# A change to a kernel

A Trainium2 kernel in raw Bass. Each change is traced through the code before it is run; then its result is given, and at the end why.

## The inputs

From the reference program:

~~~python
kernel_name = 'mk_xattn_ffn_d2_seqx_r8_54e696'
~~~

The reference program's inputs, by name, type and shape:

~~~text
x: float32 [32, 128, 128]
ctx_1024: float32 [32, 128, 128]
L0_xattn_w_q: float32 [128, 128]
L0_xattn_b_q: float32 [128]
L0_xattn_w_k: float32 [128, 128]
L0_xattn_b_k: float32 [128]
L0_xattn_w_v: float32 [128, 128]
L0_xattn_b_v: float32 [128]
L0_xattn_w_o: float32 [128, 128]
L0_xattn_b_o: float32 [128]
L0_ffn_gate_w: float32 [8, 128]
L0_ffn_expert_w: float32 [8, 128, 128]
L1_xattn_Wq: float32 [128, 128]
L1_xattn_bq: float32 [128]
L1_xattn_Wk: float32 [128, 128]
L1_xattn_bk: float32 [128]
L1_xattn_Wv: float32 [128, 128]
L1_xattn_bv: float32 [128]
L1_xattn_Wo: float32 [128, 128]
L1_xattn_bo: float32 [128]
L1_ffn_router_w: float32 [128, 8]
L1_ffn_gate_proj: float32 [8, 128, 352]
L1_ffn_up_proj: float32 [8, 128, 352]
L1_ffn_down_proj: float32 [8, 352, 128]
~~~

## The kernel

This version passes the check below. Parts that the changes do not touch are left out, as marked.

~~~python
from contextlib import ExitStack
import concourse.bass as bass
from concourse import mybir
ALU = mybir.AluOpType
ACT = mybir.ActivationFunctionType
AX_X = mybir.AxisListType.X
F32 = mybir.dt.float32
BF16 = mybir.dt.bfloat16
FP16 = mybir.dt.float16
I32 = mybir.dt.int32
B = 32
T = 128
D = 128
H = 16
DH = D // H
G = 4
NG = B // G
GT = G * T
VW = DH + 1
H2 = H // 2
RUNS = ((0, 0, 3), (3, 0, 2), (5, 0, 1))
K_RUNS = ((0, 0, 3), (3, 1, 2), (5, 2, 1))
PROD = 6 * DH
HALF = 64
AHEAD = 3
QK_BUFS = 3
QK_IN = 16 * 2 * 2 * len(RUNS)
STORED = 16
C4 = 4
NC = H // C4
E = 8
F = 352
FCH = ((0, 128), (128, 128), (256, 96))
SLOTS = 2 * B + E
# ... lines 35 to 40 stand in the diff
    return max(count, 0) if isinstance(count, int) else count
class Group:
    def __init__(self, turn, p):
        self.turn, self.p, self.n = turn, p, turn * 2 + p
    def after(self):
        return Group(self.turn, 1) if self.p == 0 else Group(self.turn + 1, 0)
    def before(self):
        return Group(self.turn, 0) if self.p == 1 else Group(self.turn - 1, 1)
class Seq:
    def __init__(self, g, b):
        self.g, self.b, self.m, self.p, self.turn = g, b, g.n * G + b, b % 2, g.n * (G // 2) + b // 2
    def ahead(self, k):
        if 0 <= self.b + k < G:
            return Seq(self.g, self.b + k)
        return Seq(self.g.after(), self.b + k - G) if k > 0 else Seq(self.g.before(), self.b + k + G)
def all_groups(eng, body, count=NG):
    for n in range(count):
        body(Group(n // 2, n % 2))
def middle_groups(eng, body, count=NG):
    for n in range(1, count - 1):
        body(Group(n // 2, n % 2))
def seq(n):
    return 0 <= n < B
class Batch:
    def __init__(self, i, start, count):
        self.i, self.p, self.start, self.count, self.last = i, i % ROWS, start, count, start + count - 1
        self.halves = count // G
        self.halves_before = start // G
        self.sent_before = 0
    def applies(self, b):
        return self.last + 5 + b // G
    def turns(self, h):
        return self.last + 6 + h
    def scores(self):
        return self.last + 5 + self.halves
    def counts(self):
        return self.scores() + 2
    def moves(self, b):
        return self.counts() + 1 + b
def batches(counts):
    out, start, sent = [], 0, [0] * ROWS
    for i, c in enumerate(counts):
        out.append(Batch(i, start, c))
        out[i].sent_before = sent[i % ROWS]
        sent[i % ROWS] += SENT * c
        start += c
    return out
SENT = 16 * 2
# ... lines 89 to 94 stand in the diff
LAST_TILES = Group(NQ // 2 - 1, 1)
class Stage:
    def __init__(self, sync, tensor, scalar, vector, gpsimd):
        self.sync, self.tensor, self.scalar, self.vector, self.gpsimd = sync, tensor, scalar, vector, gpsimd
def build(nc, a, out):
    ctx = ExitStack()
    in_use = []
    def sem(name):
        in_use.append(nc.alloc_semaphore(name=name))
        return in_use[-1]
    def clear_semaphores():
        nc.clear_and_free_semaphores(in_use)
        nc.all_engine_barrier()
        in_use.clear()
    def scratch(name, shape, dt):
        return nc.dram_tensor(name, shape, dt, kind="Internal").ap()
    with ctx:
        def sb(name, shape, dt=F32, to=ctx):
            return to.enter_context(nc.sbuf_tensor(name, shape, dt))
        banks = ctx.enter_context(nc.psum_tensor("bank", [128, 8 * 512], F32))
# ... lines 115 to 122 stand in the diff
        ident4h = sb("ident4h", [128, 4, HALF], BF16)
        future_h = sb("future_h", [128, 2, 128], BF16)
        earlier_tokens = sb("earlier_tokens", [128, 128], BF16)
        all_tokens = sb("all_tokens", [128, 128], BF16)
        tile_no_i, tile_no = sb("tile_no_i", [128, SLOTS], I32), sb("tile_no", [128, SLOTS])
        wq = [sb(f"wq{l}", [128, D]) for l in range(2)]
        wk = [sb(f"wk{l}", [128, D]) for l in range(2)]
        wv = [sb(f"wv{l}", [128, D]) for l in range(2)]
        wo = [sb(f"wo{l}", [128, D]) for l in range(2)]
        bq = [sb(f"bq{l}", [128, 1]) for l in range(2)]
        bk = [sb(f"bk{l}", [128, 1]) for l in range(2)]
        bv = [sb(f"bv{l}", [128, D]) for l in range(2)]
        bo = [sb(f"bo{l}", [128, D]) for l in range(2)]
        expert0_w = sb("expert0_w", [128, E, D])
        gate0_w = sb("gate0_w", [128, E])
        x_res = sb("x_res", [128, B, D])
        minus_half, minus_one, epsilon = (sb(k, [128, G]) for k in ("minus_half", "minus_one", "epsilon"))
# ... lines 140 to 146 stand in the diff
        weights_in = nc.alloc_semaphore(name="weights_in")
        pick = sb("pick", [128, H2, T], BF16)
        attn = ExitStack()
        qq = [sb(f"qq{p}", [128, H2, GT], BF16, attn) for p in range(QK_BUFS)]
        kk = [sb(f"kk{p}", [128, H2, GT], BF16, attn) for p in range(QK_BUFS)]
        values = [sb(f"values{l}", [128, B, H, VW], to=attn) for l in range(2)]
        early_in = [nc.alloc_semaphore(name=f"early_in{l}") for l in range(2)]
        def load_side(eng, l, g, side, signal):
            tile, src, runs = (qq, q_parts[g], RUNS) if side == "q" else (kk, k_parts[l][g], K_RUNS)
            for slot, part, count in runs:
                by_half = src[part:part + count].rearrange("c d (a i) t -> a (c d) i t", a=2)
                for s in range(2):
                    row = s * HALF + slot * DH
                    eng.dma_start(tile[g % QK_BUFS][row:row + count * DH], by_half[s]).then_inc(signal, 16)
        def store_parts(eng, to, tile, signal):
            eng.dma_start(to.rearrange("c d h t -> (d h) c t"), tile[:]).then_inc(signal, 16)
        def prepare():
            loaded, zeroed = sem("p_loaded"), sem("p_zeroed")
            turned, kept, made, counted = sem("p_turned"), sem("p_kept"), sem("p_made"), sem("p_counted")
            picked, halved = sem("p_picked"), sem("p_halved")
            with ExitStack() as own, nc.Block() as block:
                w_raw = [sb(f"w_raw{i}", [128, D], to=own) for i in range(4)]
                qk_raw = [sb(f"qk_raw{i}", [128, D], to=own) for i in range(2)]
                e_raw = sb("e_raw", [128, E, D], to=own)
                g_raw = sb("g_raw", [E, D], to=own)
                loads = [(w_raw[i][:], a[n]) for i, n in enumerate(
                    ("L0_xattn_w_q", "L0_xattn_w_k", "L0_xattn_w_v", "L0_xattn_w_o"))]
                loads += [(g_raw[:], a["L0_ffn_gate_w"]),
                          (e_raw[:], a["L0_ffn_expert_w"].rearrange("e f h -> f e h")),
                          (qk_raw[0][:], a["L1_xattn_Wq"]), (qk_raw[1][:], a["L1_xattn_Wk"]),
                          (wv[1][:], a["L1_xattn_Wv"]), (wo[1][:], a["L1_xattn_Wo"])]
                for l, pre in enumerate(("L0_xattn_b_", "L1_xattn_b")):
                    loads += [(bq[l][:], a[pre + "q"].rearrange("(h d) -> d h", d=DH)),
                              (bk[l][:], a[pre + "k"].rearrange("(h d) -> d h", d=DH)),
                              (bv[l][:], a[pre + "v"].partition_broadcast(128)),
                              (bo[l][:], a[pre + "o"].partition_broadcast(128))]
                @block.sync
                def _(sp):
                    for to, src in loads:
                        sp.dma_start(to, src, allow_slow_non_contiguous=True).then_inc(loaded, 16)
                    sp.wait_ge(loaded, 16 * len(loads))
                    sp.wait_ge(made, 4)
                    for a in range(2):
                        to = slice(a * HALF, (a + 1) * HALF)
                        for k in range(2):
                            of = slice(k * HALF, (k + 1) * HALF)
                            sp.dma_start(future_h[to, k, :], future[of, :]).then_inc(halved, 16)
                        sp.dma_start(ident4h[to, :, :], ident4[0:HALF, :, 0:HALF]).then_inc(halved, 16)
                    sp.wait_ge(halved, 96)
                @block.gpsimd
                def _(pool):
                    pool.memset(ident[:], 0.0).then_inc(zeroed, 1)
                    pool.memset(ident4[:], 0.0).then_inc(zeroed, 1)
                    pool.memset(future[:], 0.0).then_inc(zeroed, 1)
                    pool.memset(pick[:], 0.0).then_inc(zeroed, 1)
                    pool.memset(earlier_tokens[:], 1.0).then_inc(zeroed, 1)
                    pool.memset(all_tokens[:], 1.0)
                    pool.iota(tile_no_i[:], pattern=[[1, SLOTS]], base=0, channel_multiplier=0).then_inc(counted, 1)
                    pool.memset(minus_half[:], -0.5).then_inc(made, 1)
# ... lines 206 to 219 stand in the diff
                                       pattern=[[0, 4], [-1, 128]], channel_multiplier=1).then_inc(made, 1)
                    pool.affine_select(out=future[:], in_=future[:], compare_op=ALU.is_ge, fill=NEG, base=0,
                                       pattern=[[1, 128]], channel_multiplier=-1).then_inc(made, 1)
                    pool.affine_select(out=earlier_tokens[:], in_=earlier_tokens[:], compare_op=ALU.is_gt, fill=0.0,
                                       base=0, pattern=[[1, 128]], channel_multiplier=-1)
                    for i in range(4):
                        if i:
                            pool.wait_ge(picked, i)
                        pool.affine_select(out=pick[:], in_=pick[:], compare_op=ALU.not_equal, fill=1.0,
                                           base=-(i // 2 * HALF + i % 2 * H2), pattern=[[-1, H2], [0, T]],
                                           channel_multiplier=1).then_inc(picked, 1)
                    for l in range(2):
                        pool.memset(values[l][:, :, :, DH:VW], 1.0)
                @block.tensor
                def _(pe):
                    pe.wait_ge(loaded, 16 * len(loads))
                    pe.wait_ge(made, 4)
                    for i in range(4):
                        pe.transpose(bank[0][:, i * D:(i + 1) * D], w_raw[i][:], ident[:])
                    for e in range(E):
                        pe.transpose(bank[1 + e // 4][:, e % 4 * D:(e % 4 + 1) * D], e_raw[:, e, :], ident[:])
                    pe.transpose(bank[3][:, 0:E], g_raw[:], ident[0:E, 0:E]).then_inc(turned, 1)
                @block.vector
                def _(dve):
                    dve.wait_ge(counted, 1)
                    dve.tensor_copy(tile_no[:], tile_no_i[:])
                    dve.wait_ge(loaded, 16 * len(loads))
                    for i, w in enumerate((wq, wk)):
                        dve.tensor_copy(w[1][:].rearrange("p (d h) -> p d h", d=DH),
                                        qk_raw[i][:].rearrange("p (h d) -> p d h", d=DH))
                    dve.wait_ge(turned, 1)
                    for i, w in enumerate((wq, wk)):
                        dve.tensor_copy(w[0][:].rearrange("p (d h) -> p d h", d=DH),
                                        bank[0][:, i * D:(i + 1) * D].rearrange("p (h d) -> p d h", d=DH))
                    for i, w in enumerate((wv, wo)):
                        dve.tensor_copy(w[0][:], bank[0][:, (i + 2) * D:(i + 3) * D])
                    for c in range(2):
                        dve.tensor_copy(expert0_w[:, 4 * c:4 * c + 4, :], bank[1 + c][:].rearrange("p (e d) -> p e d", e=4))
                    dve.tensor_copy(gate0_w[:], bank[3][:, 0:E]).then_inc(kept, 1)
        def row_stats(dve, g, src, ln):
            for t in range(G):
                last = dve.bn_stats(ln.stats[g.p][:, t, :], src[:, t, :])
            last.then_inc(ln.stats_s, 1)
            dve.wait_ge(ln.stats_s, g.n + 1)
            dve.wait_ge(ln.shift_s, earlier(g.n - 1))
            dve.memset(dve_cell[:], 0.0)
            for t in range(G):
                last = dve.bn_aggr(ln.mv[g.p][:, t, :], ln.stats[g.p][:, t, :])
            last.then_inc(ln.mv_s, 1)
        def row_rstd(pool, g, ln):
            pool.wait_ge(ln.mv_s, g.n + 1)
            pool.tensor_tensor(ln.veps[g.p][:], ln.mv[g.p][:, :, 1], epsilon[:], ALU.add).then_inc(ln.veps_s, 1)
            pool.wait_ge(ln.xn_s, earlier(g.n - 1))
            pool.tensor_tensor(ln.minus[g.p][:], ln.mv[g.p][:, :, 0], minus_one[:], ALU.mult)
            pool.wait_ge(ln.veps_s, g.n + 1)
            pool.tensor_tensor(ln.rstd[g.p][:], ln.veps[g.p][:], minus_half[:], ALU.pow).then_inc(ln.rstd_s, 1)
            pool.wait_ge(ln.rstd_s, g.n + 1)
            pool.tensor_tensor(ln.shift[g.p][:], ln.minus[g.p][:], ln.rstd[g.p][:], ALU.mult).then_inc(ln.shift_s, 1)
        def row_apply(act, g, src, ln):
            act.wait_ge(ln.shift_s, g.n + 1)
            for t in range(G):
                last = act.activation(ln.xn[g.p][:, t, :], src[:, t, :], ACT.Identity, scale=ln.rstd[g.p][:, t:t + 1],
                                      bias=ln.shift[g.p][:, t:t + 1])
            last.then_inc(ln.xn_s, 1)
        class Norm:
            def __init__(self, name, own):
                two = lambda k, shape: [sb(f"{name}_{k}{p}", shape, to=own) for p in range(2)]
                self.stats, self.mv = two("stats", [128, G, 6]), two("mv", [128, G, 2])
                self.veps, self.minus, self.rstd, self.shift = (two(k, [128, G]) for k in ("veps", "minus", "rstd", "shift"))
                self.xn = two("xn", [128, G, D])
                self.stats_s, self.mv_s, self.veps_s, self.rstd_s, self.shift_s, self.xn_s = (
# ... lines 291 to 293 left out
        def project():
# ... lines 295 to 300 left out
            with ExitStack() as own, nc.Block() as block:
                two = lambda k, shape, dt=F32: [sb(f"pj_{k}{p}", shape, dt, own) for p in range(2)]
                ln = Norm("pj_ln", own)
                c_g, c_t, x_t = two("c", [128, G, D]), two("ct", [128, GT]), two("xt", [128, GT])
                parts = [[sb(f"pj_parts{p}{i}", [128, 3, GT], BF16, own) for i in range(3)] for p in range(2)]
                rest = [sb(f"pj_rest{i}", [128, GT], to=own) for i in range(3)]
# ... lines 307 to 313 left out
                def _(sp):
# ... lines 315 to 319 left out
                    def store(g):
                        for i, (_, _, to) in enumerate(items):
                            sp.wait_ge(part2, g.n * 3 + i + 1)
                            store_parts(sp, to[g.n], parts[g.p][i], kq_out[g.p][i])
# ... lines 324 to 408 left out
                def _(dve):
# ... lines 410 to 419 left out
                    def keep_values(g):
                        for l in range(2):
                            dve.wait_ge(v_ps, g.n * 2 + l + 1)
                            dve.tensor_tensor(
                                values[l][:, g.n * G:(g.n + 1) * G, :, 0:DH],
                                v_bank[l][:].rearrange("t (b h d) -> t b h d", b=G, d=DH),
                                bv[l][:].unsqueeze(1).broadcast_to([128, G, D]).rearrange("t b (h d) -> t b h d", d=DH),
# ... lines 427 to 436 left out
                def _(pool):
# ... lines 438 to 442 left out
                    def bias(g):
                        pool.wait_ge(ln.xn_s, g.n + 1)
                        pool.tensor_tensor(x_of(g), x_of(g), bo[0][:].unsqueeze(1).broadcast_to([128, G, D]), ALU.add)
# ... lines 446 to 454 left out
        def attention(l, own):
# ... lines 456 to 464 left out
            PAIRS = NC // 2
            ST = 2 if causal else 3
            END = B + 3
            neg_max = [sb(f"nm{l}{p}", [128, H], to=own) for p in range(2)]
            max_parts = [sb(f"mp{l}{p}", [128, 2, HALF], BF16, own) for p in range(2)]
            max_t = [sb(f"mt{l}{p}", [128, T], BF16, own) for p in range(3)]
            probs_pair = [sb(f"pr{l}{u}", [128, 2 * C4 * T], to=own) for u in range(PAIRS)]
            probs = [probs_pair[c // 2][:, c % 2 * C4 * T:(c % 2 + 1) * C4 * T] for c in range(NC)]
            o_t = [sb(f"ot{l}{p}", [128, C4 * T], to=own) for p in range(2)]
            rec = [sb(f"rc{l}{p}", [128, H], to=own) for p in range(2)]
            o_n = [sb(f"on{l}{p}", [128, D], to=own) for p in range(2)]
            o_nt = [sb(f"ont{l}{p}", [128, T], to=own) for p in range(2)]
# ... lines 477 to 479 left out
            if causal:
# ... lines 481 to 487 left out
                new = lambda name, shape, dt=F32: sb(f"rr{name}", shape, dt, own)
                row = [new(f"row{p}", [128, 2, BMAX, ROW]) for p in range(ROWS)]
# ... lines 490 to 497 left out
                place, place_i = new("place", [128, 2, BMAX]), [new(f"pli{p}", [128, 2, BMAX], I32) for p in range(ROWS)]
                free, base = new("free", [128, E]), new("base", [128, E])
                count, tiles, first, value = (new(k, [128, E]) for k in ("count", "tiles", "first", "value"))
# ... lines 501 to 521 left out
            def on_tensor(pe):
                def hide(pair, of):
                    for turn in range(2):
                        for a in range(2):
                            to = pair[a].rearrange("p (j c) -> p j c", c=T)
                            pe.matmul(to[:, :, half(turn, HALF)], of[half(a, HALF), turn, :], ident4h[half(a, HALF), :, :],
# ... lines 528 to 550 left out
                def scores_t(n, u):
# ... lines 552 to 556 left out
                    to = [st_bank[(k + a) % ST] for a in range(2)]
                    for j in range(C4):
                        for a in range(2):
                            pe.matmul(to[a][:, j * T:(j + 1) * T], kk[buf][half(a, PROD), u * C4 + j, t],
                                      qq[buf][half(a, PROD), u * C4 + j, t], start=True, stop=False, skip_group_check=True)
                        for a in range(2):
                            mm = pe.matmul(to[a][:, j * T:(j + 1) * T], pick[half(a, HALF), u * C4 + j, :],
                                           max_t[n % 3][half(a, HALF), :], start=False, stop=True, skip_group_check=True)
                    mm.then_inc(st_ps, 1)
                def mix(n, c):
# ... lines 567 to 574 left out
                    for j in range(C4):
                        mm = pe.matmul(o_bank[32 * j:32 * j + VW, c * T:(c + 1) * T],
                                       values[l][:, n, c % 2 * H2 + c // 2 * C4 + j, :], probs[c][:, j * T:(j + 1) * T],
                                       start=True, stop=True)
                    mm.then_inc(pv_s, 1)
                def turn_output(n):
                    pe.wait_ge(ot_s, n + 1)
                    pe.wait_ge(norm_s, n)
                    for c in range(NC):
                        to = c % 2 * PAIRS + c // 2
                        mm = pe.transpose(ot_bank[:, to * T:(to + 1) * T], o_t[n % 2][:, c * T:(c + 1) * T], ident[:])
# ... lines 586 to 607 left out
                def count_tokens(bt):
# ... lines 609 to 612 left out
                    for b in range(bt.count):
                        mm = pe.matmul(r_bank[:, (b + 1) * E:(bt.count + 1) * E].rearrange("t (b e) -> t b e", e=E),
                                       all_tokens[:], of[:, b:b + 1, :].broadcast_to([128, bt.count - b, E]),
# ... lines 616 to 728 left out
            def on_vector(dve):
# ... lines 730 to 741 left out
                def normalise(n):
# ... lines 743 to 747 left out
                    dve.tensor_tensor(o_n[n % 2][:].rearrange("q (h d) -> q h d", d=DH), view[:, :, 0:DH],
                                      rec[n % 2][:].unsqueeze(2).broadcast_to([128, H, DH]), ALU.mult
# ... lines 750 to 770 left out
                def of_batch(bt):
                    some, shape = slice(0, bt.count), [128, bt.count, E]
                    return some, shape, r_bank[:, 0:bt.count * E].rearrange("t (b e) -> t b e", e=E), (
                        lambda x: x[:, some].unsqueeze(2).broadcast_to(shape))
                def choose(bt, part):
                    some, shape, sc, wide = of_batch(bt)
                    ranks = rank[:, 0, :].unsqueeze(1).broadcast_to(shape)
# ... lines 778 to 796 left out
                def locate(bt, part):
                    some, shape, before, wide = of_batch(bt)
                    hots, hp = hot[:, :, some], hot_pos[:, :, some]
                    if part == 0:
                        dve.wait_ge(count_ps, bt.i + 1)
                        step(dve.tensor_tensor(pos[:, some], before, free[:].unsqueeze(1).broadcast_to(shape), ALU.add))
                        dve.tensor_tensor(free[:], free[:], r_bank[:, bt.count * E:(bt.count + 1) * E], ALU.add)
                        step(dve.tensor_tensor(hp, hots, pos[:, some].unsqueeze(1).broadcast_to([128, 2, bt.count, E]),
# ... lines 805 to 814 left out
                def list_tiles():
                    step(dve.tensor_tensor(count[:], free[:], base[:], ALU.subtract))
                    step(dve.scalar_tensor_tensor(
                        out=more[:], in0=tile_no[:, 0:B].unsqueeze(1).broadcast_to([128, E, B]), scalar=float(T),
                        in1=count[:].unsqueeze(2).broadcast_to([128, E, B]), op0=ALU.mult, op1=ALU.is_lt))
# ... lines 820 to 828 left out
                    step(dve.tensor_tensor(first[:], last_tile[:], tiles[:], ALU.subtract))
                    step(dve.scalar_tensor_tensor(out=value[:], in0=first[:], scalar=-float(T), in1=base[:],
                                                  op0=ALU.mult, op1=ALU.add))
                    step(dve.tensor_tensor(jump[:, 0:E - 1], value[:, 1:E], value[:, 0:E - 1], ALU.subtract))
                    step(dve.tensor_scalar(jump[:, E - 1:E], value[:, E - 1:E], -1.0, float(E * LIST - 2 * B * T),
                                           ALU.mult, ALU.add))
                    step(dve.tensor_tensor(passed[:], tile_no[:].unsqueeze(2).broadcast_to([128, SLOTS, E]),
                                           last_tile[:].unsqueeze(1).broadcast_to([128, SLOTS, E]), ALU.is_ge))
                    step(dve.tensor_reduce(expert[:], passed[:], AX_X, ALU.add))
                    step(dve.tensor_scalar(expert[:], expert[:], float(E - 1), None, ALU.min))
                    step(dve.tensor_copy(tile_expert[:], expert[:]))
                    step(dve.tensor_tensor(passed[:], passed[:], jump[:].unsqueeze(1).broadcast_to([128, SLOTS, E]), ALU.mult))
                    step(dve.tensor_reduce(expert[:], passed[:], AX_X, ALU.add))
                    step(dve.scalar_tensor_tensor(out=expert[:], in0=tile_no[:], scalar=float(T), in1=expert[:],
                                                  op0=ALU.mult, op1=ALU.add))
                    dve.tensor_copy(tile_row[:], expert[:]).then_inc(listed_s, 1)
                if causal:
                    for c in both:
                        dve.memset(both[c][:], 0.0).then_inc(no_s, 1)
                    dve.tensor_scalar(free[:], tile_no[:, 0:E], float(LIST), None, ALU.mult)
                    dve.tensor_scalar(base[:], tile_no[:, 0:E], float(LIST), None, ALU.mult).then_inc(no_s, 1)
                    dve.wait_ge(no_s, len(both) + 1)
                for n in range(-AHEAD, END):
                    if seq(n - 3):
                        add(n - 3)
                    if seq(n + AHEAD):
                        reduce_pair(n + AHEAD, 0)
                    if causal and seq(n + 2):
                        low(n + 2)
                    if seq(n - 2):
                        normalise(n - 2)
                    for bt in BATCHES if causal else ():
                        if n == bt.applies(0):
                            deviation(bt)
                        if n == bt.scores() + 1:
                            choose(bt, 1)
                        if n == bt.counts():
                            locate(bt, 0)
                    if seq(n + AHEAD):
                        reduce_pair(n + AHEAD, 1)
                    if n == -1:
                        dve.wait_ge(max_s, AHEAD * PAIRS)
                        dve.memset(o_bank[:], 0.0).then_inc(zero_s, 1)
                    if causal and seq(n - 4):
                        aggregate(n - 4)
                    if causal and seq(n - 3):
                        stats(n - 3)
                    for bt in BATCHES if causal else ():
                        if n == bt.scores():
                            choose(bt, 0)
                        if n == bt.scores() + 1:
                            choose(bt, 2)
                        if n == bt.counts():
                            locate(bt, 1)
                if causal:
                    list_tiles()
            def on_gpsimd(pool):
                def mask(n, u):
                    pool.wait_ge(exp_s, n * NC + 2 * u + 2)
                    pool.affine_select(out=probs_pair[u][:], in_=probs_pair[u][:], compare_op=ALU.is_ge, fill=0.0, base=0,
                                       pattern=[[0, 2 * C4], [1, T]], channel_multiplier=-1).then_inc(masked_s, 1)
                def split(n):
                    high_half, low_half, of = halves_of_maxima(n)
                    pool.wait_ge(max_s, (n + 1) * PAIRS)
                    pool.wait_ge(mt_ps, earlier(n - 1))
                    pool.tensor_copy(high_half, of).then_inc(hi_s, 1)
                    pool.wait_ge(hi_s, n + 1)
                    pool.tensor_tensor(low_half, of, high_half, ALU.subtract).then_inc(split_s, 1)
                def power(bt):
                    some = slice(bt.start, bt.start + bt.count)
                    pool.wait_ge(mv_s, bt.start + bt.count)
                    pool.tensor_tensor(veps[:, some], mv[:, some, 1], epsilon[:], ALU.add).then_inc(veps_s, 1)
                    pool.wait_ge(veps_s, bt.i + 1)
                    pool.tensor_tensor(rstd[:, some], veps[:, some], minus_half[:], ALU.pow).then_inc(power_s, 1)
                def tag(bt):
                    pool.wait_ge(moved[bt.p], bt.sent_before)
                    pool.iota(row[bt.p][:, :, 0:bt.count, D + 1:ROW].bitcast(I32), pattern=[[1, 2], [2, bt.count], [1, 1]],
# ... lines 906 to 911 stand in the diff
                        pool.wait_ge(tagged, bt.i + 1)
                    pool.indirect_dma_start(
                        sorted_in[:], bass.IndirectOffsetOnAxis(ap=place_i[bt.p][:, k, b:b + 1], axis=0),
                        row[bt.p][:, k, b, :], None).then_inc(moved[bt.p], 16)
                def moves(n, k):
                    for bt in BATCHES if causal else ():
                        for b in range(bt.count):
                            if n == bt.moves(b):
                                move(bt, b, k)
                for p in range(2):
                    pool.memset(max_parts[p][:], 0.0).then_inc(cleared, 1)
                pool.wait_ge(cleared, 2)
                for n in range(-AHEAD, END):
                    for bt in BATCHES if causal else ():
                        if n == bt.applies(0):
                            power(bt)
                    if causal and seq(n):
                        mask(n, 0)
                    if not causal and seq(n + 2):
                        split(n + 2)
                    moves(n, 0)
                    if causal and seq(n):
                        mask(n, 1)
                    moves(n, 1)
                    for bt in BATCHES if causal else ():
                        if n == bt.turns(0):
                            tag(bt)
            stage = Stage(on_sync, on_tensor, on_scalar, on_vector, on_gpsimd)
            if causal:
                stage.banks_read = ((max_s, B * PAIRS), (exp_s, B * NC), (ot_s, B), (norm_s, B), (y_s, B), (weighed_s, len(BATCHES)))
                stage.listed = listed_s
                stage.rows_moved = [(moved[p], sum(SENT * bt.count for bt in BATCHES if bt.p == p)) for p in range(ROWS)]
            return stage
# ... lines 945 to 951 stand in the diff
            q_turned, q_kept, q_ps = s("q_turned"), s("q_kept"), s("q_ps")
            part0, rest0, part1, part2 = s("part0"), s("rest0"), s("part1"), s("part2")
            with ExitStack() as own, nc.Block() as block:
                two = lambda name, shape, dt=F32: [sb(f"e0{name}{p}", shape, dt, own) for p in range(2)]
                ln, q_ln = Norm("e0_ln", own), Norm("e0_qln", own)
                xn_t, q_t = (two(k, [128, G * D]) for k in ("xt", "qt"))
                top, best = two("top", [128, G]), two("best", [128, G])
                tie, ranked = two("tie", [128, G, E]), two("rk", [128, G, E])
# ... lines 960 to 965 stand in the diff
                    return x_res[:, g.n * G:(g.n + 1) * G, :]
                def x_flat(g):
                    return x_of(g).rearrange("t g d -> t (g d)")
                @block.sync
                def _(sp):
                    def store_queries(g):
                        sp.wait_ge(part2, g.n + 1)
                        store_parts(sp, q_parts[g.n], parts[g.p], q_out[g.p])
                    def early(g):
                        sp.wait_ge(q_out[g % 2], STORED * (g // 2 + 1))
                        load_side(sp, 1, g, "q", early_in[1])
                    def load_weights():
                        sp.dma_start(router_w[:], a["L1_ffn_router_w"]).then_inc(weights_in, 16)
                        sp.dma_start(gate_w[:], a["L1_ffn_gate_proj"].rearrange("e d f -> d e f")).then_inc(weights_in, 16)
                        sp.dma_start(up_w[:], a["L1_ffn_up_proj"].rearrange("e d f -> d e f")).then_inc(weights_in, 16)
# ... lines 981 to 1001 stand in the diff
                        pool.wait_ge(ln.xn_s, g.n + 1)
                        pool.wait_ge(q_ln.xn_s, earlier(g.n - 1))
                        pool.tensor_tensor(x_flat(g), x_flat(g), ln.xn[g.p][:].rearrange("t g d -> t (g d)"), ALU.add
                                           ).then_inc(sum_s, 1)
                    def cut(g):
                        pool.wait_ge(part1, g.n + 1)
                        pool.tensor_tensor(parts[g.p][:, 2, :], rest[:], parts[g.p][:, 1, :], ALU.subtract).then_inc(part2, 1)
                    def bias(g):
                        pool.wait_ge(q_ln.xn_s, g.n + 1)
                        pool.tensor_tensor(x_of(g), x_of(g), bo[1][:].unsqueeze(1).broadcast_to([128, G, D]), ALU.add)
                    row_rstd(pool, FIRST, ln)
# ... lines 1013 to 1018 stand in the diff
                        row_rstd(pool, g.before(), q_ln)
                        if not last:
                            add_rows(g.after())
                        cut(g.before())
                        bias(g.before())
                    middle_groups(pool, body)
                    body(LAST, last=True)
                    row_rstd(pool, LAST, q_ln)
                    cut(LAST)
                    bias(LAST)
                @block.vector
                def _(dve):
                    def stats(g):
                        row_stats(dve, g, x_of(g), ln)
                    def route(g):
                        view, p = sc_bank[:, 0:G * E].rearrange("t (g e) -> t g e", e=E), g.p
                        dve.wait_ge(sc_ps, g.n + 1)
                        dve.tensor_reduce(top[p][:], view, AX_X, ALU.max).then_inc(top_s, 1)
                        dve.wait_ge(top_s, g.n + 1)
                        dve.tensor_tensor(tie[p][:], view, top[p][:].unsqueeze(2).broadcast_to([128, G, E]), ALU.is_ge
                                          ).then_inc(tie_s, 1)
                        dve.wait_ge(tie_s, g.n + 1)
                        dve.tensor_tensor(ranked[p][:], tie[p][:], rank[:], ALU.mult).then_inc(rank_s, 1)
                        dve.wait_ge(rank_s, g.n + 1)
                        dve.tensor_reduce(best[p][:], ranked[p][:], AX_X, ALU.max).then_inc(best_s, 1)
                        dve.wait_ge(best_s, g.n + 1)
                        dve.wait_ge(hot_ps, earlier((g.n - 1) * E))
                        dve.tensor_tensor(hot[p][:], ranked[p][:], best[p][:].unsqueeze(2).broadcast_to([128, G, E]),
                                          ALU.is_equal).then_inc(hot_s, 1)
                    def choose(g, e):
                        dve.wait_ge(hot_ps, g.n * E + e + 1)
                        dve.wait_ge(y_ps, earlier(g.n * E + e - 1))
                        dve.tensor_tensor(chosen[e % 2][:], hot_bank[e % 2][:], xn_t[g.p][:], ALU.mult).then_inc(chosen_s, 1)
                    def add(g):
                        dve.wait_ge(z_ps, g.n + 1)
                        dve.wait_ge(sum_s, g.n + 1)
                        dve.tensor_tensor(x_flat(g), z_bank[:], x_flat(g), ALU.add).then_inc(z_s, 1)
                    def query_stats(g):
                        dve.wait_ge(z_s, g.n + 1)
                        row_stats(dve, g, x_of(g), q_ln)
                    def query_rest(g):
                        dve.wait_ge(part0, g.n + 1)
                        dve.wait_ge(part2, earlier(g.n))
                        dve.scalar_tensor_tensor(out=rest[:], in0=q_bank[:], scalar=bq[1][:], in1=parts[g.p][:, 0, :],
                                                 op0=ALU.add, op1=ALU.subtract).then_inc(rest0, 1)
                    def body(g, first=False, last=False):
                        choose(g, 0)
                        if not last:
                            stats(g.after())
                        choose(g, 1)
                        if not first:
                            add(g.before())
                        choose(g, 2)
                        if not first:
                            query_stats(g.before())
                        choose(g, 3)
                        choose(g, 4)
                        choose(g, 5)
                        choose(g, 6)
                        if not last:
                            route(g.after())
                        choose(g, 7)
                        if not first:
                            query_rest(g.before())
                    stats(FIRST)
                    route(FIRST)
                    body(FIRST, first=True)
                    middle_groups(dve, body)
                    body(LAST, last=True)
                    add(LAST)
                    query_stats(LAST)
                    query_rest(LAST)
                @block.tensor
                def _(pe):
# ... lines 1093 to 1105 left out
                    def spread(g, e):
# ... lines 1107 to 1109 left out
                        for t in range(G):
                            mm = pe.matmul(hot_bank[e % 2][:, t * T:(t + 1) * T],
                                           hot[g.p][:, t, e:e + 1].broadcast_to([128, 128]), ident4[:, 0, :],
# ... lines 1113 to 1136 left out
                    def body(g, first=False, last=False):
                        if first:
# ... lines 1139 to 1142 left out
                        for e in range(E):
# ... lines 1144 to 1150 left out
                            if e == 5 and not first:
                                turn_queries(g.before())
                            if e == 6 and not first:
# ... lines 1154 to 1159 left out
                    body(FIRST, first=True)
# ... lines 1161 to 1166 left out
                def _(act):
# ... lines 1168 to 1194 left out
                    def body(g, first=False, last=False):
# ... lines 1196 to 1198 left out
                        if not first:
# ... lines 1200 to 1203 left out
                        if not first:
# ... lines 1205 to 1207 left out
                    body(FIRST, first=True)
# ... lines 1209 to 1214 left out
        def run_experts(routed, mine):
# ... lines 1216 to 1221 left out
            x_g, x_t, y_g = two("x", [128, G, ROW]), two("xt", [128, GT]), two("y", [128, D])
            share, result, aside = two("sh", [128, G]), two("re", [128, G], I32), sb("exas", [128, G], to=mine)
# ... lines 1224 to 1230 left out
            def on_sync(sp):
# ... lines 1232 to 1234 left out
                def load(g):
                    sp.wait_ge(turned, earlier(g.n - 1))
                    sp.wait_ge(tags_s, earlier(g.n - 1))
                    for t in range(G):
                        at = sp.value_load(tile_row[0:1, bass.ds(g.n * G + t, 1)], min_val=0, max_val=E * LIST + E * T - T)
                        sp.dma_start(x_g[g.p][:, t, :], sorted_in[bass.ds(at, T)]).then_inc(x_in[g.p], 16)
                all_groups(sp, load, NQ)
            def on_gpsimd(pool):
                def send(q):
# ... lines 1244 to 1247 left out
                    pool.indirect_dma_start(
                        results[:], bass.IndirectOffsetOnAxis(ap=result[q.g.p][:, q.b:q.b + 1], axis=0),
# ... lines 1250 to 1254 left out
            def on_tensor(pe):
# ... lines 1256 to 1285 left out
                def body(g, first=False, last=False):
                    experts = {}
                    for t in range(G):
# ... lines 1289 to 1291 left out
                        if not (first and t < 2):
                            down(q.ahead(-2), experts[t - 2] if t >= 2 else expert_of(pe, q.ahead(-2)))
                        if not (first and t < 1):
# ... lines 1295 to 1301 left out
                body(FIRST, first=True)
# ... lines 1303 to 1307 left out
            def on_scalar(act):
# ... lines 1309 to 1329 left out
                def body(g, first=False, last=False):
                    for t in range(G):
                        q = Seq(g, t)
                        gate(q)
                        if not (first and t < 2):
                            keep_out(q.ahead(-2))
                        if not (first and t < 1):
# ... lines 1337 to 1340 left out
                body(FIRST, first=True)
# ... lines 1342 to 1346 left out
            def on_vector(dve):
# ... lines 1348 to 1352 left out
                def keep_tags(g):
# ... lines 1354 to 1357 left out
                    tags = x_g[g.p][:, :, D + 1:ROW].bitcast(I32)
                    dve.scalar_tensor_tensor(out=aside[:].unsqueeze(2), in0=tags, scalar=float(SPARE),
                                             in1=odd_slot[:].unsqueeze(2), op0=ALU.is_ge, op1=ALU.mult).then_inc(aside_s, 1)
# ... lines 1361 to 1374 left out
        def combine(x_dst, ran):
            s = lambda name: sem(f"co_{name}")
            y_in, first_s, sum_s, x_out = [s(f"y_in{n}") for n in range(NG)], s("first"), s("sum"), s("x_out")
            by_token = results[0:SPARE].rearrange("(t c) d -> t (c d)", t=T)
# ... lines 1379 to 1403 left out
        with ExitStack() as own:
            cross = attention(0, own)
# ... lines 1406 to 1424 left out
        with ExitStack() as own:
            causal = attention(1, own)
            experts = run_experts(causal, own)
# ... lines 1428 to 1458 left out
def kernel(**inputs):
# ... lines 1460 to 1470 left out
    return ran.results[0]["out"]
~~~

## The check

Each version is built for the chip and then run in the instruction-level simulator with its race detector on. The run must end, and the outputs must be finite and agree with the reference within bounds. A version can fail by a data race, a semaphore race, a deadlock, NaN or inf, wrong values, a read of memory that it has not written, or a refusal by the build. The simulator fills memory that was never written with NaN and refuses most reads of bytes that still belong to an earlier tile.

## Change 1, to the kernel above

~~~diff
--- before.py
+++ after.py
@@ -35,6 +35,7 @@
 ROW = D + 2
 LIST = B * T + T
 SPARE = 2 * B * T
+PAD = LIST // T // 3
 NEG = -1e30
 EPS = 1e-5
 def earlier(count):
@@ -89,6 +90,7 @@
 BMAX = 4
 ROWS = 3
 BATCHES = batches((BMAX,) * (B // BMAX))
+FILLED = 16 * (3 * E + 1)
 WEIGHTS_IN = 16 * (3 + len(FCH))
 FIRST, LAST = Group(0, 0), Group(NG // 2 - 1, 1)
 NQ = SLOTS // G
@@ -115,8 +117,8 @@
         bank = [banks[:, i * 512:(i + 1) * 512] for i in range(8)]
         q_parts = scratch("q_parts", (NG, 3, DH, H, GT), BF16)
         k_parts = scratch("k_parts", (2, NG, 3, DH, H, GT), BF16)
-        sorted_in = scratch("sorted_in", (E * LIST + E * T, ROW), F32)
-        results = scratch("results", (SPARE + 2 * T, D), F32)
+        sorted_in = scratch("sorted_in", (E * LIST + PAD * T, ROW), F32)
+        results = scratch("results", (SPARE + 2 * PAD * T, D), F32)
         ident = sb("ident", [128, 128])
         ident4 = sb("ident4", [128, 4, 128], BF16)
         future = sb("future", [128, 128], BF16)
@@ -140,7 +142,7 @@
         pool_cell, dve_cell = sb("pool_cell", [128, NC]), sb("dve_cell", [128, 1])
         rank = sb("expert_rank", [128, G, E])
         odd_slot = sb("odd_slot", [128, G])
-        padding = sb("padding", [128, 1, ROW])
+        filled = nc.alloc_semaphore(name="filled")
         gate_w, up_w, down_w = sb("gate_w", [128, E, F]), sb("up_w", [128, E, F]), sb("down_w", [128, E, len(FCH), D])
         router_w = sb("router_w", [128, E])
         tile_expert, tile_row = sb("tile_expert", [128, SLOTS], I32), sb("tile_row", [128, SLOTS], I32)
@@ -206,14 +208,11 @@
                     pool.memset(epsilon[:], EPS)
                     pool.memset(minus_one[:], -1.0)
                     for t in range(G):
-                        pool.memset(odd_slot[:, t:t + 1], float(t % 2 * T))
+                        pool.memset(odd_slot[:, t:t + 1], float(t % 2 * PAD * T))
                     pool.memset(pool_cell[:], 0.0)
                     for e in range(E):
                         pool.memset(rank[:, :, e], float(E - e))
-                    pool.memset(padding[:], 0.0).then_inc(zeroed, 1)
-                    pool.wait_ge(zeroed, 6)
-                    pool.iota(padding[:, :, ROW - 1:ROW].bitcast(I32), pattern=[[1, 1], [1, 1]], base=SPARE,
-                              channel_multiplier=1)
+                    pool.wait_ge(zeroed, 5)
                     pool.affine_select(out=ident[:], in_=ident[:], compare_op=ALU.not_equal, fill=1.0, base=0,
                                        pattern=[[-1, 128]], channel_multiplier=1).then_inc(made, 1)
                     pool.affine_select(out=ident4[:], in_=ident4[:], compare_op=ALU.not_equal, fill=1.0, base=0,
@@ -906,6 +905,7 @@
                               base=bt.start * 2, channel_multiplier=2 * B).then_inc(tagged, 1)
                 def move(bt, b, k):
                     if b == 0 and k == 0:
+                        pool.wait_ge(filled, FILLED)
                         pool.wait_ge(placed_s, bt.i + 1)
                         pool.wait_ge(weighed_s, bt.i + 1)
                         pool.wait_ge(laid_s, bt.halves_before + bt.halves)
@@ -945,7 +945,7 @@
         def experts0():
             s = lambda name: sem(f"e0_{name}")
             q_out = [s(f"q_out{p}") for p in range(2)]
-            filled = s("filled")
+            blank, tagged = s("blank"), s("tagged")
             sum_s, turned, kept, sc_ps = s("sum"), s("turned"), s("kept"), s("sc_ps")
             top_s, tie_s, rank_s, best_s, hot_s = s("top"), s("tie"), s("rank"), s("best"), s("hot")
             hot_ps, chosen_s, y_ps, y_s, z_ps, z_s = s("hot_ps"), s("chosen"), s("y_ps"), s("y"), s("z_ps"), s("z")
@@ -960,6 +960,7 @@
                 hot = two("hot", [128, G, E], BF16)
                 chosen, y_t = two("ch", [128, GT]), sb("e0y", [128, GT], to=own)
                 parts, rest = two("parts", [128, 3, GT], BF16), sb("e0rest", [128, GT], to=own)
+                padding = sb("padding", [128, PAD, ROW], to=own)
                 t_bank, sc_bank, hot_bank, y_bank, z_bank, qt_bank, q_bank = (
                     bank[0], bank[1], bank[2:4], bank[4], bank[5], bank[6], bank[7])
                 def x_of(g):
@@ -981,21 +982,22 @@
                         for f, (f0, fn) in enumerate(FCH):
                             sp.dma_start(down_w[0:fn, :, f, :], a["L1_ffn_down_proj"][:, f0:f0 + fn, :].rearrange("e f d -> f e d")
                                          ).then_inc(weights_in, 16)
-                    def fill(first, n):
-                        sp.dma_start(sorted_in[first:first + n * T].rearrange("(n p) d -> p n d", p=T),
-                                     padding[:, 0:1, :].broadcast_to([128, n, ROW])).then_inc(filled, 16)
+                    def fill(first):
+                        sp.dma_start(sorted_in[first:first + PAD * T].rearrange("(p n) d -> p (n d)", p=T),
+                                     padding[:].rearrange("p n d -> p (n d)")).then_inc(filled, 16)
                     for g in range(QK_BUFS):
                         load_side(sp, 1, g, "k", early_in[1])
                     load_weights()
-                    fill(E * LIST, E)
+                    sp.wait_ge(tagged, 1)
+                    fill(E * LIST)
                     for n in range(NG):
-                        fill(n * LIST, LIST // T)
                         store_queries(Group(n // 2, n % 2))
                         if n >= 2 and n - 2 < QK_BUFS:
                             early(n - 2)
+                        for third in range(3):
+                            fill(n * LIST + third * PAD * T)
                     for p in range(2):
                         sp.wait_ge(q_out[p], STORED * (NG // 2))
-                    sp.wait_ge(filled, 16 * (E + 1))
                 @block.gpsimd
                 def _(pool):
                     def add_rows(g):
@@ -1013,6 +1015,10 @@
                     add_rows(FIRST)
                     row_rstd(pool, FIRST.after(), ln)
                     add_rows(FIRST.after())
+                    pool.memset(padding[:], 0.0).then_inc(blank, 1)
+                    pool.wait_ge(blank, 1)
+                    pool.iota(padding[:, :, ROW - 1:ROW].bitcast(I32), pattern=[[1, PAD], [1, 1]], base=SPARE,
+                              channel_multiplier=PAD).then_inc(tagged, 1)
                     def body(g, last=False):
                         if not last:
                             row_rstd(pool, g.after(), ln)
~~~

### Trace

1. The hunks, in order.
 - `PAD = LIST // T // 3` is new.
 - `FILLED = 16 * (3 * E + 1)` is new.
 - `sorted_in` and `results` change their row counts.
 - The persistent `padding` tile goes; `filled` becomes a kernel-wide semaphore.
 - `odd_slot` holds `t % 2 * PAD * T`; the old padding memset and iota go, and `zeroed` is awaited at 5.
 - `move` gains `pool.wait_ge(filled, FILLED)`.
 - `experts0` gets semaphores `blank` and `tagged`, and `padding` `[128, PAD, ROW]` in `own`.
 - `fill` has a new shape; its calls in the loop move behind `store_queries` and `early`; the final `sp.wait_ge(filled, 16 * (E + 1))` goes.
 - Pool writes the new padding before its loop.

2. Sizes. `LIST` = 32·128 + 128 = 4224, which is 33 tiles, so `PAD` = 11 and one fill covers 1408 rows. `sorted_in` has 33792 + 1408 = 35200 rows. The first fill covers 33792..35199. For n = 0 the three start at 0, 1408 and 2816; for n = 7 they start at 29568, 30976 and 32384, ending at 33791. `NG` = 8 equals `E`, so every list is filled. There are 25 fills, 400 increments, and `FILLED` = 400. Exact.

3. Do the tags stay in range and distinct? The iota gives 8192 + 11p + n, and the view `"(p n) d -> p (n d)"` puts `padding[p, n]` at row 11p + n of its block. All starts are multiples of 1408, so a tag is 8192 + row mod 1408, distinct over any 128 consecutive rows. The largest is 9599; with the odd slot's 1408 it is 11007. `results` has 8192 + 2816 = 11008 rows. Even and odd tiles use disjoint spare ranges. This holds.

4. Can a tile load overrun? Once all experts are passed the jumps sum to 33792 − 8192. At least 64 slots are used, so slot 64 gives 33792 and slot 71 gives 34688, ending at 34816, below 35200. `max_val` is 34688. In bounds.

5. Does the `zeroed` count still match? The increments are ident, ident4, future, pick and earlier_tokens, five in all, and the sixth was the removed padding memset. `wait_ge(zeroed, 5)` needs all five. `odd_slot` keeps its writer and its G columns.

6. Are the new Pool writes legal and ordered? The memset covers 11·130 fp32 per partition, increments `blank`, and Pool waits on `blank` before the iota, which rewrites the last column as int32. The iota increments `tagged`, and SP waits `tagged` before the first fill. No padding byte is read unwritten. SP blocks there before `store_queries(0)`, after its weight and k loads. The preceding Pool calls need norm results of groups 0 and 1, which nothing printed makes depend on a query store. No cycle appears in the printed lines.

7. Who orders the fills before the moved rows? `move` waits `filled` at 400 before each batch's first scatter. All 25 fills feed that semaphore and 400 is the full sum, so partial counts cannot meet it early. `filled` comes from `nc.alloc_semaphore`, outside `in_use`, so `clear_semaphores` between blocks leaves it. The DRAM side is ordered for the scatters.

8. What orders the fills' reads of SBUF `padding` before that memory is used again? `padding` is entered in `own` of `experts0`, which closes with the block. The printed end of SP's program is:
 `for p in range(2): sp.wait_ge(q_out[p], STORED * (NG // 2))`.
 At n = 7 SP waits `part2` at 8, issues the last query store, skips `early` (n − 2 = 5 is not below 3), then issues the last three fills. Satisfying `q_out` says those stores landed; it says nothing about fills issued after them. Even a fill issued earlier is not covered: the Trainium skill's DMA page says that DMAs on one queue are not completion-ordered and that only the full completion semaphore gives the order. The only wait on `filled` is now in Pool's `move`.

9. Could the block's end cover it? Blocks here end with explicit DMA waits (`halved` at 96 in `prepare`, `q_out` in this one), and `all_engine_barrier` follows a clear of only `in_use`. A barrier of engines does not wait for these fills, which SP issued. Nothing printed waits.

10. When is `move` first reached? Batch 0 has `last` = 3 and `halves` = 1, so `scores()` = 9, `counts()` = 11 and `moves(0)` = 12. Before trip 12 the causal stage has already written many tiles: `neg_max`, `probs_pair`, `o_t`, `row`, and at its very start `free`, `base` and the `both` tiles. Pool itself memsets `max_parts` first. None of these printed writes waits on `filled`.

11. Do those tiles overlap `padding`? Known bytes before it in `experts0`'s `own`: two norms 8960, `xn_t` and `q_t` 8192, small tiles 704, `chosen` 4096, `y_t` 2048, `parts` 6144, `rest` 2048, total 32192. `padding` takes 5720, ending near 37912. In `attention(1)` the printed tiles total 15872 up to `o_nt`, and `row` adds 3·4160, giving 28352. The left-out lines 490-497 add the scoring tiles; then come `place`, `free` and `base`, then `more` and `passed`. With about 3.8 KiB in the left-out allocations, `free` and `base` fall on `padding`, and DVE writes them at stage entry. The exact offsets are not printed, so overlap with an early write is likely rather than proven. Tiles of `run_experts` filled only from moved rows would be ordered through `filled`; they do not carry the fault.

12. Space: `experts0` grows by about 5.2 KiB net of the removed persistent tile, and nothing points at a refusal.

13. Weighing: sizes, tags, counts and DRAM order close. What stays open is the lifetime of `padding`: up to three fills may still read it when its SBUF goes to causal attention tiles, with the only completion wait twelve trips into the next stage on another engine. A detector working from ordering would report a DMA read against an engine write. The forecast is a data race, with the residual chance that layout puts only later-written tiles there.

Verdict before the run: it fails with a data race (chance of passing: 30 in 100).

### Result

The version read memory that it had not written, or went out of bounds.

~~~text
RuntimeError: Attempt to read data for sbuf tensor padding (id: 158) accessed memory that's potentially conflicting with
  - rrboth4 (line 115, 
~~~

## Trying a fix

Step 8 names the fault and step 11 the overlap: a fill still reads `padding` (id 158) where `rrboth4`, one of the `both` tiles cleared at stage entry, now lies. The message is cut after "line 115,". Restoring SP's wait inside the block completes the reads before `own` closes.

~~~diff
--- before.py
+++ after.py
@@ -999,4 +999,5 @@
                     for p in range(2):
                         sp.wait_ge(q_out[p], STORED * (NG // 2))
+                    sp.wait_ge(filled, FILLED)
                 @block.gpsimd
                 def _(pool):
~~~

All 25 fills add 16 each, so the wait for 400 is reachable and holds SP until every read of `padding` has finished, before the block and `own` end. No fill waits for `move`, so no cycle arises. Space is unchanged, and the later Pool wait still finds 400 because `filled` is not cleared. The remaining risk is a hidden fault in left-out lines, such as the spare rows of `results`; it seems small. Chance of passing: 90 in 100.

The patched version passed the check.

The pass confirms that waiting for 400 in SP's program closes this conflict; the patched version was not run on a chip. The patch cures the fault but gives up the last fills' overlap with the causal stage and leaves `move`'s wait on `filled` already met. "step 11 the overlap" overstates: step 11 guessed `free` and `base`. That `rrboth4` is one of the `both` tiles is likely, as their allocation is left out.

## Why change 1 failed

The deciding rule is from the Trainium skill's DMA page: only a DMA's full completion count, not a part of it, shows that it has finished, so an engine may write the bytes that a DMA reads for another tile only once those reads are known complete: here by a wait for that count, or for the count of a later DMA on the rings that carried them. Before the change `padding` lived as long as `ctx`, and SP's `sp.wait_ge(filled, 16 * (E + 1))` stood as well. A chip could be harmed (not run): a late fill could copy overwritten bytes, spare tags included, into `sorted_in`.

The trace in hindsight. Steps 9 and 10 hold, and so does step 8 for the last three fills. The wrong part is step 13, "The forecast is a data race". It assumed that the ordering detector would speak first. The simulator also refuses a read of bytes that conflict with another tile, and a late fill is such a read. `padding` entered in `own`, with no completion wait before the block closes, showed that this refusal could come first.

Step 11 guessed `free` and `base` as the overlapping tiles; the message names another. Its sums, 32192, 37912 and 28352, recount correctly. Step 12's "about 5.2 KiB" is 5720 − 520 = 5200 bytes, about 5.1 KiB. Step 13's "twelve trips into the next stage" is off as well: the loop starts at `-AHEAD`, so `n == 12` comes after fifteen trips.

Steps 8 and 13 differ on the earlier fills, and step 8's "Even a fill issued earlier is not covered" is too broad. In the failing version no semaphore wait in `experts0` counts any of the 25 fills. Within one ring, though, a later query store's write comes after an earlier fill's read, so the `q_out` waits cover such a fill on the rings that it shares with a later store. Nothing is ordered across engines, and the last three fills have no store behind them at all. The wait in the patched version counts all 25.

To carry over. When a change moves a DMA's source tile into a shorter-lived allocation or drops the wait on that DMA, check that every write of a later tile to those bytes is ordered after the DMA's reads are known complete, for example after a wait for its full completion count. A wait before the allocation closes is one way to ensure it. In this simulator, a late read of reused bytes can be reported as a memory-ownership refusal rather than a data race.
